# A change to a kernel

A Trainium2 kernel in raw Bass. Each change is traced through the code before it is run; then its result is given, and at the end why.

## The inputs

The reference program's inputs, by name, type and shape:

~~~text
L0_attn_X: float32 [2, 1024, 128]
L0_attn_Wq: float32 [16, 128, 128]
L0_attn_bq: float32 [16, 128]
L0_attn_Wk: float32 [16, 128, 128]
L0_attn_bk: float32 [16, 128]
L0_attn_Wv: float32 [16, 128, 64]
L0_attn_bv: float32 [16, 64]
L0_attn_Wo: float32 [1024, 128]
L0_attn_bo: float32 [128]
L0_attn_gamma: float32 [128]
L0_attn_beta: float32 [128]
L0_attn_lam: float32 []
L0_ffn_index_b: int32 [256]
L0_ffn_index_t: int32 [256]
L0_ffn_sw1: float32 [64, 128]
L0_ffn_sb1: float32 [64]
L0_ffn_sw2: float32 [64, 128]
L0_ffn_sb2: float32 [64]
L0_ffn_sw3: float32 [128, 64]
L0_ffn_sb3: float32 [128]
L0_ffn_s_ln_g: float32 [64]
L0_ffn_s_ln_b: float32 [64]
L0_ffn_sg_w: float32 [1, 128]
L0_ffn_sg_b: float32 [1]
L0_ffn_eg_w: float32 [8, 128]
L0_ffn_eg_b: float32 [8]
L0_ffn_exp_bias: float32 [8]
L0_ffn_ew1: float32 [8, 64, 128]
L0_ffn_eb1: float32 [8, 64]
L0_ffn_ew2: float32 [8, 64, 128]
L0_ffn_eb2: float32 [8, 64]
L0_ffn_ew3: float32 [8, 128, 64]
L0_ffn_eb3: float32 [8, 128]
L0_ffn_sel_ln_g: float32 [64]
L0_ffn_sel_ln_b: float32 [64]
L1_attn_wq_w: float32 [128, 128]
L1_attn_wq_b: float32 [128]
L1_attn_wk_w: float32 [128, 128]
L1_attn_wk_b: float32 [128]
L1_attn_wv_w: float32 [128, 128]
L1_attn_wv_b: float32 [128]
L1_attn_wo_w: float32 [128, 128]
L1_attn_wo_b: float32 [128]
L1_ffn_W_r: float32 [128, 128]
L1_ffn_W_k: float32 [128, 128]
L1_ffn_W_v: float32 [128, 128]
L1_ffn_mu_r: float32 [128]
L1_ffn_mu_k: float32 [128]
~~~

## The kernel

This version passes the check below. Parts that the changes do not touch are left out, as marked.

~~~python
import concourse.bass as bass
from concourse import mybir
from contextlib import ExitStack
F32 = mybir.dt.float32
F16 = mybir.dt.float16
I32 = mybir.dt.int32
ALU = mybir.AluOpType
ACT = mybir.ActivationFunctionType
AX = mybir.AxisListType
B, T, E = 2, 1024, 128
NT = T // 128
TT = B * NT
N = B * T
# ... lines 14 to 17 left out
NX, HE = 8, 64
M = 256
# ... lines 20 to 24 left out
def two_layers(nc, a, out):
    ctx = ExitStack()
    with ctx:
        def sb(name, shape, dt=F32):
            return ctx.enter_context(nc.sbuf_tensor(name, shape, dt))
        def sem(name):
            return ctx.enter_context(nc.semaphore(name))
        PS = ctx.enter_context(nc.psum_tensor("PS", [128, 8, 512], F32))
        OT, MISC = PS[:, 6, :], PS[:, 7, :]
        TRB = PS[:, 6, :]
        x = sb("x", [128, TT, E])
        xT = sb("xT", [128, N])
        t1 = sb("t1", [128, TT, E])
        t2 = sb("t2", [128, TT, E])
        t3 = sb("t3", [128, TT, E])
        yT = sb("yT", [128, N])
        ering = sb("ering", [128, 8, 2, HF])
        eflat = ering[:, :, :, :].rearrange("p a b c -> p (a b c)")
# ... lines 43 to 53 left out
        ident = sb("ident", [128, 128])
        ident16 = sb("ident16", [128, 128], F16)
        ones = sb("ones", [128, 64])
# ... lines 57 to 59 left out
        ew1T = sb("ew1T", [128, NX * HE])
        ew2T = sb("ew2T", [128, NX * HE])
        ew3P = sb("ew3P", [128, NX // 2, E])
        small = sb("small", [128, 320])
        sw3T, gwT = small[0:HE, 0:128], small[:, 128:137]
        sw3B = small[0:HE + 1, 0:128]
# ... lines 66 to 69 left out
        sb12_b = sb("sb12_b", [128, 2 * HE])
        eb1_b = sb("eb1_b", [128, NX * HE])
        eb2_b = sb("eb2_b", [128, NX * HE])
        xb_b = sb("xb_b", [128, NX])
        gb_b = sb("gb_b", [128, 1 + NX])
        wvb_b = sb("wvb_b", [128, E])
        eb9 = sb("eb9", [NX + 1, E])
        cols = sb("cols", [128, 16])
        BO, WOB, MUR, MUK, SLG, SLB, LAM, ZERO, PIDX, OMR, OMK, SEG, SEB = range(13)
        ib_b = sb("ib_b", [128, 2, M], I32)
        icol = sb("icol", [128, 2, 2], I32)
        fb = sb("fb", [128, M])
        fcol = sb("fcol", [128, 2])
# ... lines 83 to 86 left out
        st6 = sb("st6", [128, TT + 2, 6])
        mv = sb("mv", [128, TT + 2, 2])
# ... lines 89 to 92 left out
        rstd = sb("rstd", [128, TT + 2])
        nb = sb("nb", [128, TT])
        wm = sb("wm", [128, 2])
        kw = sb("kw", [128, NX])
        var = sb("var", [128, 2, TT + 2])
# ... lines 98 to 104 left out
        mrow = sb("mrow", [1, N], F16)
        kmask = sb("kmask", [128, TT])
        va = sb("va", [128, TT, E])
        gt = sb("gt", [128, 2, 48])
# ... lines 109 to 115 left out
        E1 = [eflat[:, i * T:i * T + T] for i in range(4)]
        E2 = [eflat[:, (4 + i) * T:(4 + i) * T + T] for i in range(4)]
        PT = [[v.rearrange("p (k q) -> p k q", k=4) for v in pair] for pair in (
            (flat(t2), flat(t3)), (flat(va), acc[:, :, :, :].rearrange("p b s t -> p (b s t)")),
            (r16(16384, 4096).bitcast(F32), r16(20480, 4096).bitcast(F32)))]
        VS = [v.rearrange("p (k c) -> p k c", k=4) for v in (
# ... lines 122 to 132 stand in the diff
        SH, SHh = [upper[:, 1280 + 1024 * i:2304 + 1024 * i].rearrange("p (i h) -> p i h", h=HE) for i in range(2)]
        SE = flat(t3)[:, 0:1024].rearrange("p (i h) -> p i h", h=HE)
        xm = yc[:, 0:M]
        ohT = on[0:NX + 1, 0:M]
        F = osb[:, 0:M].rearrange("p (k c) -> p k c", k=2)
        RB = (osb, rcp)
# ... lines 139 to 142 left out
        QZ = [[t[:, :].bitcast(F16).rearrange("p (g t) -> p g t", g=2) for t in (flat(t1), flat(t2))],
              [r16(16384 + i * 4096, 4096).rearrange("p (g t) -> p g t", g=2) for i in range(2)]]
        hs1 = eflat[:, 2 * HF:3 * HF].bitcast(F16).rearrange("p (i c) -> p i c", i=2)
# ... lines 146 to 174 left out
        s_sub_ok = sem("s_sub_ok")
        s_tr_mm = sem("s_tr_mm")
# ... lines 177 to 192 left out
        s_yt_mm = sem("s_yt_mm")
# ... lines 194 to 199 left out
        s_zt_mm = sem("s_zt_mm")
        s_zt_ev = sem("s_zt_ev")
# ... lines 202 to 206 left out
        s_sel_mm = sem("s_sel_mm")
        s_wm_ok = sem("s_wm_ok")
        s_ln_ok = sem("s_ln_ok")
        s_yn_act = sem("s_yn_act")
        s_x2_act = sem("s_x2_act")
        s_x3_act = sem("s_x3_act")
# ... lines 213 to 218 stand in the diff
        s_gat_mm = sem("s_gat_mm")
        s_gat_ev = sem("s_gat_ev")
        s_m_mm = sem("s_m_mm")
        s_act_a = sem("s_act_a")
        s_act_b = sem("s_act_b")
        s_zs_ok = sem("s_zs_ok")
        s_zst_mm = sem("s_zst_mm")
        s_zst_ev = sem("s_zst_ev")
# ... lines 227 to 288 left out
        def chained(eng, done):
            count = [0]
            def link(ins):
                count[0] += 1
                ins.then_inc(done, 1)
                eng.wait_ge(done, count[0])
            return link
        block = ctx.enter_context(nc.Block())
        last0 = 2 * H0
# ... lines 298 to 312 left out
        def bc(name, n):
            return a[name].rearrange("(o n) -> o n", o=1).to_broadcast([128, n])
# ... lines 315 to 317 left out
        def _(sp):
# ... lines 319 to 321 left out
            def col(i, nme, done, n=128, lo=0):
                sp.dma_start(cols[lo:lo + n, i:i + 1], a[nme].rearrange("(p o) -> p o", o=1)).then_inc(done, 16)
# ... lines 324 to 329 left out
            for k in range(2):
                sp.dma_start(rawf[0:16, 3028 + 128 * k:3156 + 128 * k].rearrange("h (c d) -> h c d", c=2),
                             a["L0_attn_bk"][:, 64 * k:64 * k + 64].unsqueeze(1).to_broadcast([16, 2, 64])).then_inc(s_ld_b, 16)
# ... lines 333 to 335 left out
            sp.dma_start(cols[:, LAM:LAM + 1], a["L0_attn_lam"].rearrange("(o n) -> o n", o=1).to_broadcast([128, 1])).then_inc(s_ld_l0, 16)
            sp.dma_start(wv_s[:, :, :], a["L0_attn_Wv"][0:2].rearrange("h e d -> e h d")).then_inc(s_ld_wv, 16)
            def load_weights():
# ... lines 339 to 347 left out
                sp.dma_start(rawf[:, 2304:2816].rearrange("p (e h) -> p e h", e=NX), a["L0_ffn_ew3"].rearrange("e d h -> d e h")).then_inc(s_ld_w, 16)
                sp.dma_start(rawf[:, 2816:2880], a["L0_ffn_sw3"]).then_inc(s_ld_w, 16)
            def load_rest():
# ... lines 351 to 356 left out
                col(SLG, "L0_ffn_s_ln_g", s_ld_c, HE)
                col(SLB, "L0_ffn_s_ln_b", s_ld_c, HE)
                sp.dma_start(gam_b[:, :], bc("L0_attn_gamma", E)).then_inc(s_ld_c, 16)
                sp.dma_start(bet_b[:, :], bc("L0_attn_beta", E)).then_inc(s_ld_c, 16)
                sp.dma_start(sb12_b[:, 0:HE], bc("L0_ffn_sb1", HE)).then_inc(s_ld_c, 16)
                sp.dma_start(sb12_b[:, HE:2 * HE], bc("L0_ffn_sb2", HE)).then_inc(s_ld_c, 16)
                for row9 in (eb9[8:9, :], small[HE:HE + 1, 0:128]):
                    sp.dma_start(row9, a["L0_ffn_sb3"].rearrange("(o n) -> o n", o=1)).then_inc(s_ld_c, 16)
                for k in range(2):
                    col(SEG, "L0_ffn_sel_ln_g", s_ld_c, HE, HE * k)
                    col(SEB, "L0_ffn_sel_ln_b", s_ld_c, HE, HE * k)
                sp.dma_start(eb1_b[:, :], a["L0_ffn_eb1"].rearrange("e (o h) -> o (e h)", o=1).to_broadcast([128, NX * HE])).then_inc(s_ld_c, 16)
                sp.dma_start(eb2_b[:, :], a["L0_ffn_eb2"].rearrange("e (o h) -> o (e h)", o=1).to_broadcast([128, NX * HE])).then_inc(s_ld_c, 16)
                sp.dma_start(xb_b[:, :], bc("L0_ffn_exp_bias", NX)).then_inc(s_ld_c, 16)
                sp.dma_start(gb_b[:, 0:1], bc("L0_ffn_sg_b", 1)).then_inc(s_ld_c, 16)
                sp.dma_start(gb_b[:, 1:9], bc("L0_ffn_eg_b", NX)).then_inc(s_ld_c, 16)
                sp.dma_start(wvb_b[:, :], bc("L1_attn_wv_b", E)).then_inc(s_ld_c, 16)
                sp.dma_start(eb9[0:NX, :], a["L0_ffn_eb3"]).then_inc(s_ld_c, 16)
                sp.dma_start(ib_b[:, 0, :], bc("L0_ffn_index_b", M)).then_inc(s_ld_c, 16)
                sp.dma_start(ib_b[:, 1, :], bc("L0_ffn_index_t", M)).then_inc(s_ld_c, 16)
# ... lines 377 to 381 left out
            def spread_r(n, half):
# ... lines 383 to 389 left out
                sp.dma_start(RB[n % 2][64 * half:64 * half + 64, :],
                             scr[half:half + 1, :].to_broadcast([64, HF])).then_inc(s_rb_dma[n % 2][half], 16)
# ... lines 392 to 396 left out
            for n in range(-1, last0 + 1):
                h, b = divmod(n, 2)
                own = 0 <= n < last0
# ... lines 400 to 411 left out
                if own and n % 4 == 2 and n + 2 < last0:
# ... lines 413 to 417 left out
                if n + 1 < last0:
                    swap_q(n + 1)
                if n == -1:
                    sp.dma_start(bv_b[:, :], a["L0_attn_bv"].rearrange("h (o d) -> o (h d)", o=1).to_broadcast([128, H0 * D0])).then_inc(s_ld_l0, 16)
# ... lines 422 to 450 left out
            def sums_back1(hf):
# ... lines 452 to 456 left out
                for j in range(4):
                    sp.dma_start(rcp[32 * j:32 * j + 32, :], scr1[j * HF:j * HF + HF].rearrange(
                        "(o q) -> o q", o=1).to_broadcast([32, HF])).then_inc(s_rcp_dma1, 16)
# ... lines 460 to 481 left out
        def _(pool):
            P = nc.gpsimd
            link = chained(pool, s_pool_chain)
            for idt in (ident, ident16):
                link(P.memset(idt[:, :], 0.0))
                P.affine_select(out=idt[:, :], in_=idt[:, :], compare_op=ALU.not_equal, fill=1.0, base=0,
                                pattern=[[-1, 128]], channel_multiplier=1).then_inc(s_ident_ok, 1)
            P.memset(ones[:, :], 1.0).then_inc(s_ones_ok, 1)
            def scale_q(h):
# ... lines 491 to 493 left out
                P.tensor_scalar(wq_s[:, :], wq_raw[:, :], SCALE0, 1.0, ALU.mult, ALU.mult).then_inc(s_wqs_ok, 1)
            def subtract(n, s):
# ... lines 496 to 498 left out
                P.tensor_scalar(e2, e2, rho[:, s:s + 1], 1.0, ALU.mult, ALU.mult).then_inc(s_scl_ok, 1)
                pool.wait_ge(s_scl_ok, q + 1)
                P.tensor_tensor(e1, e1, e2, ALU.subtract).then_inc(s_sub_ok, 1)
# ... lines 502 to 505 left out
            def prepare(n, s):
                if (n, s) == (1, 0):
                    pool.wait_ge(s_ld_c, 16 * N_CONST)
                    link(P.tensor_copy(fi, ib_b[:, :, :]))
                    link(P.tensor_copy(fc, icol[:, :, :]))
                if (n, s) == (1, 1):
                    link(P.tensor_scalar(fb[:, :], fi[:, 0, :], float(T), 1.0, ALU.mult, ALU.mult))
                    link(P.tensor_tensor(fb[:, :], fb[:, :], fi[:, 1, :], ALU.add))
                if (n, s) == (1, 2):
                    link(P.tensor_scalar(fcol[:, :], fc[:, 0, :], float(T), 1.0, ALU.mult, ALU.mult))
                    P.tensor_tensor(fcol[:, :], fcol[:, :], fc[:, 1, :], ALU.add).then_inc(s_idx_ok, 1)
                    pool.wait_ge(s_idx_ok, 1)
                if (n, s) == (1, 3):
                    P.memset(cols[:, ZERO:ZERO + 1], 0.0)
                    link(P.iota(cols[:, PIDX:PIDX + 1], [[0, 1]], base=0, channel_multiplier=1,
                                allow_small_or_imprecise_dtypes=True))
                    pool.wait_ge(s_xt_mm, 4)
                    P.iota(t1[:, :, :].rearrange("p a b -> p (a b)"), [[1, N]], base=0, channel_multiplier=0,
                           allow_small_or_imprecise_dtypes=True).then_inc(s_iota_ok, 1)
                if (n, s) == (1, 5):
                    link(P.memset(row[0:1, :, :], 0.0))
                    for qk in range(2):
                        link(P.tensor_copy(r4(4 * qk)[:, :, :, 0:8],
                                           bias1[0:1, qk, :].rearrange("o (g j d) -> o g j d", g=4, j=4)))
                if (n, s) in ((1, 6), (1, 7)):
                    for qk in range(2):
                        r = s - 5
                        link(P.tensor_copy(r4(4 * qk)[:, :, :, 8 * r:8 * r + 8],
                                           bias1[0:1, qk, :].rearrange("o (g j d) -> o g j d", g=4, j=4)))
                if (n, s) == (2, 0):
                    link(P.memset(r4(0)[:, :, :, 24:25], 1.0))
                    link(P.memset(r4(4)[:, :, :, 25:27], -1.0))
                    signs = row[0:1, 8:10, :].rearrange("o g (j c) -> o g j c", j=4)
                    link(P.memset(signs[:, 0, :, 16:24], -1.0))
                    P.memset(signs[:, 1, :, 8:16], -1.0).then_inc(s_b1_ok, 1)
                if (n, s) == (2, 1):
                    for e in range(NX):
                        P.memset(kw[:, e:e + 1], float(NX - e))
                    link(P.memset(sel[:, :, :], 0.0))
                    for e in range(2):
                        r = slice(HE * e, HE * e + HE)
                        for i in range(4):
                            link(P.tensor_copy(sel[r, i, 2 * i + e:2 * i + e + 1], cols[r, SEB:SEB + 1]))
                    P.tensor_copy(sel[0:HE, 4, 8:9], cols[0:HE, SLB:SLB + 1]).then_inc(s_sel_ok, 1)
                if (n, s) == (2, 3):
                    pool.wait_ge(s_wm_ok, 1)
                    link(P.memset(wqa[:, :, :, :], 0.0))
                if (n, s) in ((2, 4), (2, 5), (2, 6)):
                    for qk in range(2):
                        r = s - 4
                        link(P.tensor_copy(
                            wqa[:, qk, :, :].rearrange("p g (j c) -> p (g j) c", j=4)[:, :, 8 * r:8 * r + 8],
                            wt[:, WQT + qk, :].rearrange("p (h d) -> p h d", d=8)))
                if (n, s) == (2, 7):
                    P.memset(wo1[:, :, :], 0.0).then_inc(s_wqa_ok, 1)
                if (n, s) == (3, 0):
                    link(P.tensor_scalar(gam_b[:, :], gam_b[:, :], OUT_SCALE, 1.0, ALU.mult, ALU.mult))
                    link(P.tensor_scalar(bet_b[:, :], bet_b[:, :], OUT_SCALE, 1.0, ALU.mult, ALU.mult))
                if n == 3 and 1 <= s < 5:
                    pool.wait_ge(s_xn_ok, TT)
                    at = slice(4 * s - 4, 4 * s)
                    P.tensor_tensor(x[:, at, :], x[:, at, :], bet_b[:, :].unsqueeze(1).to_broadcast([128, 4, E]),
                                    ALU.add).then_inc(s_xb_ok, 1)
            scale_q(0)
            for n in range(last0):
                h, b = divmod(n, 2)
                for s in range(8):
                    subtract(n, s)
# ... lines 574 to 581 stand in the diff
                    pool.wait_ge(s_pv1, 30 * (n - 1))
                pool.wait_ge(s_v1_ev, 1)
                P.tensor_copy(vst[:, b, :, :, 0:8], va[:, b * NT:b * NT + NT, 32 * g:32 * g + 32].rearrange(
                    "p k (j d) -> p k j d", j=4)).then_inc(s_stv_ok, 1)
            def weigh1(hf):
                pool.wait_ge(s_rcp_dma1, 64 * (hf + 1))
                if hf > 0:
                    pool.wait_ge(s_y1_mm, hf)
                P.tensor_tensor(on[:, :], osb[:, :], rcp[:, :], ALU.mult).then_inc(s_on1_ok, 1)
            def parts1(hf):
# ... lines 592 to 596 left out
                P.tensor_copy(c4[:, :, 0, :], cmv).then_inc(s_chi1, 1)
                pool.wait_ge(s_chi1, hf + 1)
                P.tensor_tensor(c4[:, :, 1, :], cmv, c4[:, :, 0, :], ALU.subtract).then_inc(s_c_ok1, 1)
            def add_out1(hf):
# ... lines 601 to 605 left out
                P.tensor_tensor(yT[:, at], yT[:, at], yc[:, :], ALU.add).then_inc(s_y1_ok, 1)
# ... lines 607 to 621 left out
            for j in range(3):
                pool.wait_ge(s_om_ok, j + 1)
                at = slice(4 * j, 4 * j + 4)
                P.tensor_tensor(t3[:, at, :], t3[:, at, :], x[:, at, :], ALU.add).then_inc(s_o_ok, 1)
        @block.scalar
        def _(act):
            A = nc.scalar
            roots = [0]
            def root(lo=0, hi=TT):
                roots[0] += 1
                act.wait_ge(s_var_ok, roots[0])
                A.activation(var[:, 1, lo:hi], var[:, 0, lo:hi], ACT.Sqrt).then_inc(s_root_ok, 1)
            def keep_x(i, bank):
                act.wait_ge(s_xt_mm, i + 1)
                A.activation(xT[:, 512 * i:512 * i + 512], PS[:, bank, :], ACT.Copy).then_inc(s_xt_ev, 1)
            def keep_w(i):
                act.wait_ge(s_wprep_mm, i + 1)
                if i == 0:
                    A.activation(sw3T, MISC[0:64, 0:128], ACT.Copy)
                    A.activation(gwT, MISC[:, 128:137], ACT.Copy).then_inc(s_wprep_ev, 1)
# ... lines 642 to 644 left out
                A.activation(dst, MISC, ACT.Copy).then_inc(s_wprep_ev, 1)
            act.wait_ge(s_bias_mm, 1)
            A.activation(bqk[:, :, 0], PS[:, 4, 256:272], ACT.Copy, scale=SCALE0)
            A.activation(bqk[:, :, 1], PS[:, 4, 288:304], ACT.Copy)
            A.activation(bqk[:, :, 2], PS[:, 4, 320:336], ACT.Copy).then_inc(s_bias_ev, 1)
# ... lines 650 to 652 left out
            root(NT, TT)
            def exponent(n, s, p):
# ... lines 655 to 657 left out
                if p == 0:
                    at_least(act, s_tr_mm, 2 * (8 * n + s) - 6)
                A.activation((E1, E2)[p][s % 4], PS[:, bank:bank + 2, :].rearrange("p a b -> p (a b)"), ACT.Exp,
                             bias=nmx[:, 2 * s + p:2 * s + p + 1], scale=1.0,
                             accum_out=sums[:, s, p:p + 1]).then_inc(s_exp, 1)
            def keep_t(n, s, i):
                half = s // 4
                v = 2 * (8 * n + s) + i
                act.wait_ge(s_tr_mm, v + 1)
                if s % 4 == 0 and i == 0:
                    at_least(act, s_pv_mm, n - 1 + half)
                A.activation(PT[(2 * n + half) % 3][i][:, :, (s % 4) * 128:(s % 4) * 128 + 128],
                             TRB.rearrange("p (k q) -> p k q", k=4), ACT.Copy).then_inc(s_tr_ev, 1)
            def high_k(m, part):
# ... lines 672 to 674 left out
                A.activation(KT[m % 2][:, part, 0, :], PS[:, 2, :] if (m, part) == (0, 1) else MISC, ACT.Identity,
                             bias=bqk[:, m // 2, 1 + part:2 + part]).then_inc(s_khi_ok, 1)
            def high_q(m):
                act.wait_ge(s_q_mm, m + 1)
                at_least(act, s_fill, 16 * (m - 1))
                A.activation(QT[m % 2][:, 0, :], PS[:, Q_PAIR:Q_PAIR + 2, :].rearrange("p a b -> p (a b)"),
                             ACT.Identity, bias=bqk[:, m // 2, 0:1]).then_inc(s_qhi_ok, 1)
            for n in range(-1, last0 + 1):
                prv, own, nxt = n >= 1, 0 <= n < last0, n + 1 < last0
                for s in range(8):
# ... lines 685 to 688 left out
                    if s == 2 and n == -1:
# ... lines 690 to 693 left out
                        A.activation(gt[:, 0, 0:1], bqk[:, 0, 0:1], ACT.Exp)
# ... lines 695 to 714 left out
            def shifted(dst, src, lo, done):
                for i in range(lo, lo + NT // 2):
                    ins = A.activation(dst[:, i, :], src(i), ACT.Identity, scale=rstd[:, i:i + 1], bias=nb[:, i:i + 1])
                ins.then_inc(done, 1)
            def zeros(dst):
                act.wait_ge(s_iota_ok, 1)
                return A.activation(dst, cols[:, ZERO:ZERO + 1].to_broadcast([128, 2048]), ACT.Copy)
            def keep_x2(i):
                act.wait_ge(s_x2t_mm, i + 1)
                A.activation(xT[:, 512 * i:512 * i + 512], PS[:, i % 2, :], ACT.Copy).then_inc(s_x2t_ev, 1)
            def keep_z(i):
                act.wait_ge(s_zt_mm, i + 1)
                A.activation(yT[0:64, 512 * i:512 * i + 512], PS[0:64, 2 + i % 2, :], ACT.Identity,
                             scale=cols[0:64, SLG:SLG + 1], bias=cols[0:64, SLB:SLB + 1]).then_inc(s_zt_ev, 1)
            def gate(k):
                act.wait_ge(s_act_a, k)
            for b in range(2):
                lo = NT * b
                root(lo, lo + NT)
# ... lines 734 to 739 stand in the diff
                act.wait_ge(s_ln_ok, 2 * b + 2)
                shifted(va, lambda i: x[:, i, :], lo, s_x2_act)
                if b == 0:
                    keep_x2(0)
                    keep_x2(1)
                    zeros(flat(t2))
            act.wait_ge(s_act_a, 1)
            A.activation(SE[:, 0:NT, :], SH[:, 0:NT, :], ACT.Sigmoid).then_inc(s_act_b, 1)
            act.wait_ge(s_gat_mm, 1)
            A.activation(xm, PS[:, 6, 0:M], ACT.Copy).then_inc(s_gat_ev, 1)
# ... lines 750 to 752 left out
            A.activation(gt[:, :, 0:9], gt[:, :, 0:9], ACT.Sigmoid).then_inc(s_gate_b, 1)
            act.wait_ge(s_gate_a, 2)
            A.activation(gt[:, :, 36:37], gt[:, :, 35:36], ACT.Sigmoid).then_inc(s_gate_b, 1)
            act.wait_ge(s_act_a, 2)
            A.activation(ME[:, :, :, :].rearrange("p k e h -> p (k e h)"), MH[:, :, :, :].rearrange(
                "p k e h -> p (k e h)"), ACT.Sigmoid).then_inc(s_act_b, 1)
            act.wait_ge(s_act_a, 3)
            A.activation(SE[:, NT:TT, :], SH[:, NT:TT, :], ACT.Sigmoid).then_inc(s_act_b, 1)
            keep_z(0)
            keep_z(1)
# ... lines 763 to 775 stand in the diff
            keep_z(3)
            for b in range(2):
                act.wait_ge(s_ln_ok, 5 + b)
                shifted(t3, lambda i: x[:, i, :], NT * b, s_x3_act)
                for i in (2 * b, 2 * b + 1):
                    act.wait_ge(s_x3t_mm, i + 1)
                    A.activation(xT[:, 512 * i:512 * i + 512], PS[:, 4 + i, :], ACT.Copy).then_inc(s_x3t_ev, 1)
            A.activation(gt[:, 0, 0:1], cols[:, ZERO:ZERO + 1], ACT.Exp)
            for i in range(32):
# ... lines 785 to 790 left out
                A.activation(hs1[:, i % 2, :], PS[:, 4 + i % 4, :], ACT.Identity, scale=pcol[:, 8 + qk:9 + qk],
                             bias=pcol[:, 10 + 4 * qk + g:11 + 4 * qk + g]).then_inc(s_p1_x, 1)
            def copy_out1(hf):
# ... lines 794 to 796 left out
                A.activation(osb[:, :], OT, ACT.Copy).then_inc(s_os1_ok, 1)
            def ct_copy1(i):
# ... lines 799 to 801 left out
                A.activation(cts[:, :], CT16[0:8, :], ACT.Copy).then_inc(s_ct_ev1, 1)
            def copy_y1(hf):
                act.wait_ge(s_y1_mm, hf + 1)
                if hf < 4:
                    A.activation(yT[:, hf * HF:hf * HF + HF], MISC, ACT.Identity,
                                 bias=cols[:, WOB:WOB + 1]).then_inc(s_yc1_ok, 1)
# ... lines 808 to 810 left out
                A.activation(yc[:, :], MISC, ACT.Copy).then_inc(s_yc1_ok, 1)
            def open_r(j):
                act.wait_ge(s_r_mm, j + 1)
                A.activation(t1[:, 4 * j:4 * j + 4, :].rearrange("p a b -> p (a b)"), PS[:, BR[j], :],
                             ACT.Sigmoid).then_inc(s_r_ev, 1)
            for n in range(-1, last1 + 1):
                for t in range(32):
# ... lines 818 to 821 left out
                    if 0 <= n < last1:
# ... lines 823 to 827 left out
                        A.activation(ering[:, c % 8, :, :], PS[:, at:at + 2, :], ACT.Exp,
                                     scale=SCALE1).then_inc(s_exps1, 1)
# ... lines 830 to 843 left out
        def _(dve):
            V = nc.vector
            link = chained(dve, s_dve_chain)
            A3 = lambda ap, n: ap.unsqueeze(1).to_broadcast([128, n, ap.shape[1]])
            B3 = lambda ap, w: ap.unsqueeze(2).to_broadcast([128, ap.shape[1], w])
            def stats(tile, lo=0, hi=TT):
                for i in range(lo, hi):
                    ins = V.bn_stats(st6[:, i, :], tile(i))
                link(ins)
                for i in range(lo, hi):
                    ins = V.bn_aggr(mv[:, i, :], st6[:, i, :])
                link(ins)
# ... lines 856 to 864 left out
            def norm_x(lo):
                for i in range(lo, lo + NT):
                    V.tensor_scalar(t1[:, i, :], x[:, i, :], mv[:, i, 0:1], rstd[:, i:i + 1], ALU.subtract,
# ... lines 868 to 873 left out
            stats(lambda i: x[:, i, :], NT, TT)
# ... lines 875 to 877 left out
            def last_tiles(dst, src, lo):
                for i in range(lo + NT // 2, lo + NT):
                    ins = V.tensor_scalar(dst[:, i, :], src(i), mv[:, i, 0:1], rstd[:, i:i + 1], ALU.subtract, ALU.mult)
                return ins
            def weights_of_rows():
                dve.wait_ge(s_idx_ok, 1)
                for k in range(2):
                    ins = V.tensor_scalar(yc[:, k * M:k * M + M], fb[:, :], fcol[:, k:k + 1], None, ALU.is_equal)
                link(ins)
                link(V.reduce_sum(wm[:, :], yc[:, :].rearrange("p (k m) -> p k m", k=2), AX.X))
                V.reciprocal(wm[:, :], wm[:, :]).then_inc(s_wm_ok, 1)
            def constants():
# ... lines 890 to 893 left out
                V.tensor_tensor(eb9[:, :], eb9[:, :], MISC[0:NX + 1, 128:256], ALU.add).then_inc(s_b1_ev, 1)
                for qk in range(2):
                    ins = V.tensor_scalar(pcol[:, 10 + 4 * qk:14 + 4 * qk], pcol[:, 4 * qk:4 * qk + 4],
                                          pcol[:, 8 + qk:9 + qk], None, ALU.mult)
                ins.then_inc(s_pcol_ok, 1)
                V.tensor_scalar(cols[:, OMR:OMR + 1], cols[:, MUR:MUR + 1], -1.0, 1.0, ALU.mult, ALU.add)
                link(V.tensor_scalar(cols[:, OMK:OMK + 1], cols[:, MUK:MUK + 1], -1.0, 1.0, ALU.mult, ALU.add))
# ... lines 901 to 906 left out
            def weigh(n, b, s):
# ... lines 908 to 911 left out
                V.tensor_scalar(rho[:, s:s + 1], sums[:, s, 0:1], rr[:, b, 1, s:s + 1], cols[:, LAM:LAM + 1], ALU.mult,
# ... lines 913 to 930 left out
            def add_out(n):
                at = slice(n % 2 * T, n % 2 * T + T)
                dve.wait_ge(s_y_mm, n + 1)
                if n < 2:
                    dve.wait_ge(s_ld_l0, 48)
                    V.tensor_scalar(yT[:, at], PS[:, Y_PAIR:Y_PAIR + 2, :].rearrange("p a b -> p (a b)"),
                                    cols[:, BO:BO + 1], None, ALU.add).then_inc(s_y_ok, 1)
                    return
                dve.wait_ge(s_y_ok, n - 1)
                V.tensor_tensor(yT[:, at], yT[:, at], PS[:, Y_PAIR:Y_PAIR + 2, :].rearrange("p a b -> p (a b)"),
                                ALU.add).then_inc(s_y_ok, 1)
            def keep_v(v):
# ... lines 943 to 948 left out
                V.tensor_tensor(v_slot(p, b, i), MISC.rearrange("p (k d) -> p k d", k=4),
                                bv_b[:, 128 * p:128 * p + 128].unsqueeze(1).to_broadcast([128, 4, 128]),
                                ALU.add).then_inc(s_v_ev, 1)
            for n in range(-1, last0):
                prv, own, nxt = n >= 1, 0 <= n < last0, n + 1 < last0
                for s in range(8):
# ... lines 955 to 958 left out
                    if s == 0 and 1 <= n <= last0 - 2:
# ... lines 960 to 978 left out
                    if s == 0 and n >= 2:
                        add_out(n - 2)
                    if s == 2 and nxt and own:
                        low_q(n + 1)
                    if (n, s) == (1, 5):
                        weights_of_rows()
                    if (n, s) == (3, 2):
# ... lines 986 to 992 stand in the diff
                shift(lo, hi)
                link(last_tiles(yn, src, lo))
# ... lines 995 to 1001 stand in the diff
                for i in range(lo, hi):
                    ins = V.tensor_scalar(Gm[:, i, :], fb[:, :], float(128 * i), cols[:, PIDX:PIDX + 1], ALU.subtract,
                                          ALU.is_equal)
# ... lines 1005 to 1017 stand in the diff
                link(V.tensor_scalar(r.bitcast(I32), v.bitcast(I32), -0.5, 1597463007.0, ALU.mult, ALU.add))
                for _ in range(3):
                    link(V.tensor_tensor(q, r, r, ALU.mult))
                    link(V.scalar_tensor_tensor(out=q, in0=q, scalar=-0.5, in1=v, op0=ALU.mult, op1=ALU.mult))
                    link(V.scalar_tensor_tensor(out=r, in0=q, scalar=1.5, in1=r, op0=ALU.add, op1=ALU.mult))
            def moments(tile, lo, hi):
                for i in range(lo, hi):
                    ins = V.bn_stats(st6[:, i, :], tile(i))
                link(ins)
                for i in range(lo, hi):
                    ins = V.bn_aggr(mv[:, i, :], st6[:, i, :])
                link(ins)
# ... lines 1030 to 1037 left out
                link(V.tensor_tensor(SHh[:, lo:hi, :], SHh[:, lo:hi, :], SH[:, lo:hi, :], ALU.mult))
            def shared_out(b):
                lo, hi = NT * b, NT * b + NT
                e = SE[:, lo:hi, :]
                dve.wait_ge(s_act_b, (1, 3)[b])
                link(V.tensor_tensor(e, e, SHh[:, lo:hi, :], ALU.mult))
                moments(lambda i: SE[:, i, :], lo, hi)
# ... lines 1045 to 1054 stand in the diff
                            A3(gb_b[:, :], 2), ALU.add).then_inc(s_gate_a, 1)
            dve.wait_ge(s_gate_b, 1)
            link(V.tensor_tensor(gt[:, :, 9:17], gt[:, :, 1:9], A3(xb_b[:, :], 2), ALU.add))
            link(V.reduce_max(gt[:, :, 17:18], gt[:, :, 9:17], AX.X))
            link(V.tensor_tensor(gt[:, :, 18:26], gt[:, :, 9:17], gt[:, :, 17:18].to_broadcast([128, 2, 8]),
                                 ALU.is_equal))
            link(V.tensor_tensor(gt[:, :, 18:26], gt[:, :, 18:26], A3(kw[:, :], 2), ALU.mult))
            link(V.reduce_max(gt[:, :, 17:18], gt[:, :, 18:26], AX.X))
            link(V.tensor_tensor(gt[:, :, 26:34], gt[:, :, 18:26], gt[:, :, 17:18].to_broadcast([128, 2, 8]),
                                 ALU.is_equal))
            link(V.tensor_tensor(gt[:, :, 18:26], gt[:, :, 26:34], gt[:, :, 1:9], ALU.mult))
            link(V.reduce_sum(gt[:, :, 34:35], gt[:, :, 18:26], AX.X))
            V.tensor_tensor(gt[:, :, 35:36], gt[:, :, 34:35], gt[:, :, 0:1], ALU.subtract).then_inc(s_gate_a, 1)
            def e8(v):
                return v.rearrange("p (e c) -> p e c", c=HE)
            sm = PS[:, 2, 0:256].rearrange("p (k c) -> p k c", k=2)
            for k in range(2):
                dve.wait_ge(s_m_mm, 2 + k)
                V.tensor_tensor(MH[:, k, 0:NX, :], e8(PS[:, 4 + k, :]), e8(eb1_b[:, :]), ALU.add)
            dve.wait_ge(s_m_mm, 4)
            V.tensor_tensor(MH[:, :, NX, :], sm[:, :, 0:64], A3(sb12_b[:, 0:64], 2), ALU.add).then_inc(s_act_a, 1)
            for k in range(2):
                dve.wait_ge(s_m_mm, 5 + k)
                V.tensor_tensor(MHh[:, k, 0:NX, :], e8(PS[:, (7, 3)[k], :]), e8(eb2_b[:, :]), ALU.add)
            V.tensor_tensor(MHh[:, :, NX, :], sm[:, :, 64:128], A3(sb12_b[:, 64:128], 2), ALU.add).then_inc(s_m_ev, 1)
            shared_in(1)
            dve.wait_ge(s_m_ev, 1)
            mh, mhh, me = [v.rearrange("p k e h -> p (k e) h") for v in (MH, MHh, ME)]
            link(V.tensor_tensor(mhh, mhh, mh, ALU.mult))
# ... lines 1084 to 1090 stand in the diff
            r9 = rstd[:, :].rearrange("p (k e) -> p k e", k=2)
            link(V.tensor_tensor(r9, r9, gt[:, :, 38:47], ALU.mult))
            link(V.tensor_tensor(me, me, B3(mv[:, :, 0], HE), ALU.subtract))
            V.tensor_tensor(me, me, B3(rstd[:, :], HE), ALU.mult).then_inc(s_zs_ok, 1)
            shared_out(1)
            def add_sum(b, count):
                lo, hi = NT * b, NT * b + NT
                return V.tensor_tensor(x[:, lo:hi, :], x[:, lo:hi, :], PS[:, 2 * b:2 * b + 2, :].rearrange(
                    "p a (i c) -> p (a i) c", c=128), ALU.add)
            dve.wait_ge(s_sh_mm, 1)
            add_sum(0, 1).then_inc(s_t2_ok, 1)
            dve.wait_ge(s_t2_ok, 1)
            for b in range(2):
                dve.wait_ge(s_sc_mm, b + 1)
                link(add_sum(b, 1))
                moments(lambda i: x[:, i, :], NT * b, NT * b + NT)
                shift(NT * b, NT * b + NT)
                last_tiles(t3, lambda i: x[:, i, :], NT * b).then_inc(s_x3_ok, 1)
            dve.wait_ge(s_x3_ok, 2)
            dve.wait_ge(s_x3_act, 2)
            link(V.tensor_scalar(kmask[:, :], t3[:, :, 0], 0.0, None, ALU.not_equal))
            dve.wait_ge(s_x3t_ev, 4)
            V.tensor_scalar(mrow[0:1, :], xT[0:1, :], 0.0, MASKED, ALU.is_equal, ALU.mult).then_inc(s_mr_ok, 1)
            for b in range(2):
                V.tensor_copy(vst[:, b, :, :, 8:32],
                              kmask[:, b * NT:b * NT + NT].unsqueeze(2).unsqueeze(3).to_broadcast([128, NT, 4, 24])
                              ).then_inc(s_msk_ok, 1)
            dve.wait_ge(s_v1_mm, 4)
            link(V.tensor_tensor(va[:, :, :], PS[:, 0:4, :].rearrange("p a (i c) -> p (a i) c", c=128),
                                 A3(wvb_b[:, :], TT), ALU.add))
# ... lines 1121 to 1138 left out
            def norm4(j):
# ... lines 1140 to 1144 left out
                for i in range(4 * j, 4 * j + 4):
                    ins = V.tensor_scalar(t1[:, i, :], x[:, i, :], mv[:, i, 0:1], rstd[:, i:i + 1], ALU.subtract,
                                          ALU.mult)
                ins.then_inc(s_x4_ok, 1)
            def mix(j):
# ... lines 1150 to 1155 left out
                for mu, om, dst, done in ((MUK, OMK, flat(t3), s_xk_ok), (MUR, OMR, flat(va), s_xr_ok)):
                    link(V.tensor_scalar(dst[:, lo:hi], xT[:, lo:hi], cols[:, mu:mu + 1], None, ALU.mult))
                    V.scalar_tensor_tensor(out=dst[:, first:hi], in0=xT[:, first - 1:hi - 1], scalar=cols[:, om:om + 1],
                                           in1=dst[:, first:hi], op0=ALU.mult, op1=ALU.add).then_inc(done, 1)
            def square(j):
                at = slice(HF * j, HF * j + HF)
                dve.wait_ge(s_k_mm, j + 1)
                link(V.tensor_scalar(yT[:, at], PS[:, BK[j], :], 0.0, None, ALU.max))
                V.tensor_tensor(yT[:, at], yT[:, at], yT[:, at], ALU.mult).then_inc(s_k2_ok, 1)
            def open_o(j):
# ... lines 1166 to 1168 left out
                ins = V.tensor_tensor(t3[:, at, :], t1[:, at, :], PS[:, BO4[j], :].rearrange("p (i c) -> p i c", c=128),
                                      ALU.mult)
                if j < 3:
                    ins.then_inc(s_om_ok, 1)
                    return
                link(ins)
# ... lines 1175 to 1213 left out
        def _(pe):
            MM = nc.tensor.matmul
            TR = nc.tensor.transpose
            pe.wait_ge(s_ident_ok, 2)
            pe.wait_ge(s_ld_b, 48)
            TR(PS[:, 4, 256:272], rawf[0:16, 2900:3028], ident[0:16, 0:16])
            TR(PS[:, 4, 288:304], rawf[0:16, 3028:3156], ident[0:16, 0:16])
            TR(PS[:, 4, 320:336], rawf[0:16, 3156:3284], ident[0:16, 0:16]).then_inc(s_bias_mm, 1)
            def turn_x(i, bank):
                for k in range(4):
                    pe.wait_ge(s_xn_ok, 4 * i + k + 1)
                    mm = TR(PS[:, bank, k * 128:k * 128 + 128], t1[:, 4 * i + k, :], ident[:, :])
                mm.then_inc(s_xt_mm, 1)
            def turn_w(i):
                if i == 0:
                    pe.wait_ge(s_ld_w, 16 * N_W)
                    pe.wait_ge(s_klo_ok, 4)
                    TR(MISC[0:64, 0:128], rawf[:, 2816:2880], ident[:, :])
                    TR(MISC[:, 128:137], rawf[0:9, 1024:1152], ident[0:9, 0:9]).then_inc(s_wprep_mm, 1)
                    return
                pe.wait_ge(s_wprep_ev, i)
                for j in range(4):
                    at = 128 * ([0, 1, 2, 3], [4, 5, 6, 7], [9, 10, 11, 12], [13, 14, 15, 16], [18, 19, 20, 21])[i - 1][j]
                    mm = TR(MISC[:, 128 * j:128 * j + 128], rawf[:, at:at + 128], ident[:, :])
# ... lines 1238 to 1241 left out
            def scores(n, s, p):
# ... lines 1243 to 1256 left out
                elif v == 7 and n + 1 < last0:
# ... lines 1258 to 1269 left out
            def turn(n, s, i):
                if i == 0:
                    pe.wait_ge(s_sub_ok, 8 * n + s + 1)
                at_least(pe, s_tr_ev, 2 * (8 * n + s) + i)
                for j in range(4):
                    k = 4 * i + j
                    mm = TR(TRB[:, j * 128:j * 128 + 128], E1[s % 4][:, k * 128:k * 128 + 128], ident[:, :])
                mm.then_inc(s_tr_mm, 1)
# ... lines 1278 to 1289 left out
            def to_out(n):
                pe.wait_ge(s_on_ok, n + 1)
                pe.wait_ge(s_ld_wo, 32 * (n // 2 + 1))
                pe.wait_ge(s_exp, min(16 * (n + 2) - 1, 16 * last0))
                if n == last0 - 1:
# ... lines 1295 to 1340 left out
            def turn_y(b):
                pe.wait_ge(s_y_ok, last0 - 1 + b)
                pe.wait_ge(s_exp, 16 * last0)
                for i in range(NT * b, NT * b + NT):
                    mm = TR(tile_of(4 * b)(i), tok(yT, i), ident[:, :])
                    if i % 4 == 3:
                        mm.then_inc(s_yt_mm, 1)
# ... lines 1348 to 1350 left out
            for n in range(-1, last0 + 1):
                prv, own, nxt = n >= 1, 0 <= n < last0, n + 1 < last0
                for s in range(8):
# ... lines 1354 to 1385 left out
                    if s == 7 and 0 <= n <= last0 - 3:
# ... lines 1387 to 1399 left out
                    if (n, s) == (3, 2):
                        pe.wait_ge(s_klo_ok, 2 * (n + 2))
                        pe.wait_ge(s_b1_ok, 1)
                        for i in range(10):
                            mm = MM(MISC[:, i:i + 1], row[0:1, i, :], ones[0:1, 0:1], start=True, stop=True)
                        mm.then_inc(s_b1_mm, 1)
                        pe.wait_ge(s_sel_ok, 1)
                        for i in range(4):
                            MM(MISC[0:NX + 1, 128:256], sel[:, i, :], ew3P[:, i, :], start=(i == 0), stop=False)
                        MM(MISC[0:NX + 1, 128:256], sel[0:HE, 4, :], sw3T, start=False, stop=True).then_inc(s_sel_mm, 1)
                    if n == last0 and s == 2:
                        turn_y(0)
            to_out(last0 - 1)
            def turn_x2(b):
# ... lines 1414 to 1416 left out
                for i in range(NT * b, NT * b + NT):
                    mm = TR(tile_of(0)(i), va[:, i, :], ident[:, :])
                    if i % 4 == 3:
                        mm.then_inc(s_x2t_mm, 1)
            def gather(b):
                pe.wait_ge(s_gm_ok, b + 1)
                pe.wait_ge(s_tr_ev, 16 * last0)
                pe.wait_ge(s_x2_ok, b + 1)
                pe.wait_ge(s_x2_act, b + 1)
                for i in range(NT * b, NT * b + NT):
                    mm = MM(PS[:, 6, 0:M], va[:, i, :], Gm[:, i, :], start=(i == 0), stop=(i == TT - 1))
                if b == 1:
                    mm.then_inc(s_gat_mm, 1)
            def shared_h(b):
                pe.wait_ge(s_x2t_ev, 2 * b + 2)
                pe.wait_ge(s_y_ok, last0)
                for i in range(NT * b, NT * b + NT):
                    mm = MM(tile_of((2, 0)[b])(i), tok(xT, i), wt[:, SW12T, :], start=True, stop=True)
                mm.then_inc(s_h_mm, 1)
            def turn_z(b):
                pe.wait_ge(s_z_ok, b + 1)
                pe.wait_ge(s_m_ev, 1)
                at_least(pe, s_zt_ev, 2 * b)
                for i in range(NT * b, NT * b + NT):
# ... lines 1441 to 1448 stand in the diff
            turn_x2(1)
            pe.wait_ge(s_gat_ev, 1)
            for k in range(2):
                mm = MM(PS[:, 6, M + 9 * k:M + 9 * k + 9], tok(xm, k), gwT, start=True, stop=True)
            mm.then_inc(s_m_mm, 1)
            for k in range(2):
# ... lines 1455 to 1460 left out
                MM(PS[:, (7, 3)[k], :], tok(xm, k), ew2T[:, :], start=True, stop=True).then_inc(s_m_mm, 1)
            shared_h(1)
            turn_z(0)
            pe.wait_ge(s_zt_ev, 2)
            pe.wait_ge(s_h_ev, 2)
            pe.wait_ge(s_one_ok, 1)
# ... lines 1467 to 1472 stand in the diff
                    at = i % 2 * 256 + k * 128
                    mm = TR(PS[:, 4 + i // 2, at:at + 128], ME[:, k, 2 * i:2 * i + 2, :].rearrange("p e h -> p (e h)"),
                            ident[:, :])
# ... lines 1476 to 1483 stand in the diff
            for k in range(2):
                dst = PS[:, 6, k * 128:k * 128 + 128]
                at = slice(k * 128, k * 128 + 128)
                for i in range(4):
                    MM(dst, zsT[:, i, at], ew3P[:, i, :], start=(i == 0), stop=False)
# ... lines 1489 to 1495 stand in the diff
            for i in range(NT):
# ... lines 1497 to 1502 stand in the diff
                for k in range(2):
                    mm = MM(tile_of(2)(i), tok(G2[:, k, :], i), F[:, k, :], start=False, stop=(k == 1))
            mm.then_inc(s_sc_mm, 1)
            for b in range(2):
                pe.wait_ge(s_x3_ok, b + 1)
                pe.wait_ge(s_x3_act, b + 1)
                for i in range(NT * b, NT * b + NT):
                    mm = TR(tile_of(4 + 2 * b)(i), t3[:, i, :], ident[:, :])
# ... lines 1511 to 1515 left out
            def tiles(done, op):
                for i in range(TT):
# ... lines 1518 to 1581 left out
            def spread1(hf):
                pe.wait_ge(s_c_ok1, hf + 1)
                for q in range(4):
                    mm = TR(MISC.bitcast(F16)[0:8, q * 128:q * 128 + 128], c16[:, 8 * q:8 * q + 8], ident16[:, :])
# ... lines 1586 to 1596 left out
            def turn_z1(j):
# ... lines 1598 to 1604 left out
                four(BZ[j], s_z1t_mm, lambda to, i: TR(to, tok(yT, 4 * j + i), ident[:, :]))
            def turn_x4(j):
# ... lines 1607 to 1609 left out
                four(BX[j], s_x4t_mm, lambda to, i: TR(to, t1[:, 4 * j + i, :], ident[:, :]))
# ... lines 1611 to 1617 left out
            def mul_o(j):
# ... lines 1619 to 1621 left out
                four(BO4[j], s_o_mm, lambda to, i: MM(to, tok(yT, 4 * j + i), wt[:, WVV, :], start=True, stop=True))
# ... lines 1623 to 1696 left out
~~~

## The check

Each version is built for the chip and then run in the instruction-level simulator with its race detector on. The run must end, and the outputs must be finite and agree with the reference within bounds. A version can fail by a data race, a semaphore race, a deadlock, NaN or inf, wrong values, a read of memory that it has not written, or a refusal by the build. The simulator fills memory that was never written with NaN and refuses most reads of bytes that still belong to an earlier tile.

## Change 1, to the kernel above

~~~diff
--- before.py
+++ after.py
@@ -122,11 +122,11 @@
             vslot[:, 0:4, :].rearrange("p k c -> p (k c)"), vslot[:, 4:8, :].rearrange("p k c -> p (k c)"),
             r16(12288, 1024).bitcast(F32), r16(13312, 1024).bitcast(F32), r16(14336, 1024).bitcast(F32))]
         rawf = r16(16384, 8192).bitcast(F32)
-        Gm = eflat[:, 0:4096].rearrange("p (i m) -> p i m", m=M)
         G2 = eflat[:, 4096:8192].rearrange("p (k n) -> p k n", n=N)
         yn = acc[:, :, :, :].rearrange("p b s (k c) -> p (b s k) c", c=E)
         lower, upper = r16(0, 8192).bitcast(F32), r16(8192, 8192).bitcast(F32)
-        MH, MHh, ME = [lower[:, 1152 * i:1152 * i + 1152].rearrange("p (k e h) -> p k e h", k=2, e=NX + 1)
+        Gm = lower.rearrange("p (i m) -> p i m", m=M)
+        MH, MHh, ME = [eflat[:, 1152 * i:1152 * i + 1152].rearrange("p (k e h) -> p k e h", k=2, e=NX + 1)
                        for i in range(3)]
         zsT = upper[:, 0:1024].rearrange("p (i m) -> p i m", m=M)
         zmT = upper[0:HE, 1024:1280]
@@ -213,6 +213,8 @@
         s_gm_ok = sem("s_gm_ok")
         s_g2_ok = sem("s_g2_ok")
         s_one_ok = sem("s_one_ok")
+        s_oh_ok = sem("s_oh_ok")
+        s_oh_mm = sem("s_oh_mm")
         s_m_ev = sem("s_m_ev")
         s_t2_ok = sem("s_t2_ok")
         s_f_ok = sem("s_f_ok")
@@ -574,8 +576,6 @@
                     prepare(n, s)
                     if s == 6 and b == 0 and h + 1 < H0:
                         scale_q(h + 1)
-            pool.wait_ge(s_yt_mm, 4)
-            P.memset(yT[HE:HE + 1, :], 1.0).then_inc(s_one_ok, 1)
             def keep_v1(n):
                 g, b = divmod(n, 2)
                 if n >= 2:
@@ -734,6 +734,9 @@
                 act.wait_ge(s_ln_ok, 2 * b + 1)
                 shifted(yn, tile_of(4 * b), lo, s_yn_act)
                 if b == 1:
+                    act.wait_ge(s_yt_mm, 4)
+                    A.activation(yT[HE:HE + 1, :], cols[HE:HE + 1, ZERO:ZERO + 1].to_broadcast([1, N]), ACT.Identity,
+                                 scale=1.0, bias=ones[HE:HE + 1, 0:1]).then_inc(s_one_ok, 1)
                     act.wait_ge(s_pv_mm, last0)
                     zeros(rawf[:, 0:2048])
                 root(lo, lo + NT)
@@ -763,13 +766,15 @@
             act.wait_ge(s_g2_ok, 1)
             zeros(flat(t1))
             zeros(rawf[:, 2048:4096]).then_inc(s_zero_ok, 1)
+            act.wait_ge(s_oh_mm, 1)
+            A.activation(ohT, PS[0:NX + 1, 7, M:2 * M], ACT.Copy)
             for i in range(2):
                 act.wait_ge(s_zst_mm, i + 1)
                 A.activation(zsT[:, 2 * i:2 * i + 2, :].rearrange("p i m -> p (i m)"), PS[:, 4 + i, :], ACT.Identity,
                              scale=cols[:, SEG:SEG + 1], bias=0.0).then_inc(s_zst_ev, 1)
             act.wait_ge(s_zst_mm, 3)
-            A.activation(zmT, PS[0:HE, 7, 0:M], ACT.Identity, scale=cols[0:HE, SLG:SLG + 1], bias=0.0)
-            A.activation(ohT, PS[0:NX + 1, 7, M:2 * M], ACT.Copy).then_inc(s_zst_ev, 1)
+            A.activation(zmT, PS[0:HE, 2, 0:M], ACT.Identity, scale=cols[0:HE, SLG:SLG + 1],
+                         bias=0.0).then_inc(s_zst_ev, 1)
             act.wait_ge(s_eo_mm, 1)
             A.activation(F.rearrange("p k c -> p (k c)"), PS[:, 6, 0:M], ACT.Copy).then_inc(s_f_ok, 1)
             keep_z(2)
@@ -986,7 +991,7 @@
                         constants()
             weigh(last0 - 1, 1, 7)
             add_out(last0 - 2)
-            def add_y(b):
+            def sum_y(b):
                 lo, hi, src = NT * b, NT * b + NT, tile_of(4 * b)
                 dve.wait_ge(s_yt_mm, 2 * b + 2)
                 stats(src, lo, hi)
@@ -995,7 +1000,11 @@
                 dve.wait_ge(s_yn_act, b + 1)
                 link(V.tensor_tensor(yn[:, lo:hi, :], yn[:, lo:hi, :], A3(gam_b[:, :], NT), ALU.mult))
                 link(V.tensor_tensor(x[:, lo:hi, :], x[:, lo:hi, :], yn[:, lo:hi, :], ALU.add))
+            def norm_sum(b):
+                lo, hi = NT * b, NT * b + NT
                 stats(lambda i: x[:, i, :], lo, hi)
+                if b == 0:
+                    add_out(last0 - 1)
                 shift(lo, hi)
                 last_tiles(va, lambda i: x[:, i, :], lo).then_inc(s_x2_ok, 1)
             def one_hot(lo, hi):
@@ -1005,13 +1014,18 @@
                 ins.then_inc(s_gm_ok, 1)
             dve.wait_ge(s_xb_ok, 4)
             dve.wait_ge(s_iota_ok, 1)
-            add_y(0)
+            one_hot(0, NT)
+            one_hot(NT, TT)
+            dve.wait_ge(s_sub_ok, 8 * last0)
+            for k in range(2):
+                ins = V.tensor_scalar(G2[:, k, :], t1[:, :, :].rearrange("p a b -> p (a b)"), fcol[:, k:k + 1], None,
+                                      ALU.is_equal)
+            ins.then_inc(s_g2_ok, 1)
+            sum_y(0)
             normalise(last0 - 1)
-            dve.wait_ge(s_tr_mm, 16 * last0)
-            one_hot(0, NT)
-            add_out(last0 - 1)
-            one_hot(NT, TT)
-            add_y(1)
+            norm_sum(0)
+            sum_y(1)
+            norm_sum(1)
             def inverse(lo, hi):
                 v, r, q = var[:, 0, lo:hi], rstd[:, lo:hi], var[:, 1, lo:hi]
                 link(V.tensor_scalar(v, mv[:, lo:hi, 1], EPS, None, ALU.add))
@@ -1045,10 +1059,6 @@
                 link(V.tensor_tensor(e, e, B3(mv[:, lo:hi, 0], HE), ALU.subtract))
                 V.tensor_tensor(e, e, B3(rstd[:, lo:hi], HE), ALU.mult).then_inc(s_z_ok, 1)
             shared_in(0)
-            for k in range(2):
-                ins = V.tensor_scalar(G2[:, k, :], t1[:, :, :].rearrange("p a b -> p (a b)"), fcol[:, k:k + 1], None,
-                                      ALU.is_equal)
-            ins.then_inc(s_g2_ok, 1)
             shared_out(0)
             dve.wait_ge(s_m_mm, 1)
             V.tensor_tensor(gt[:, :, 0:9], PS[:, 6, M:M + 18].rearrange("p (k c) -> p k c", c=9),
@@ -1084,7 +1094,8 @@
             dve.wait_ge(s_gate_b, 2)
             link(V.tensor_tensor(gt[:, :, 37:38], gt[:, :, 36:37], wm[:, :].unsqueeze(2), ALU.mult))
             V.tensor_tensor(gt[:, :, 38:46], gt[:, :, 26:34], gt[:, :, 37:38].to_broadcast([128, 2, 8]), ALU.mult)
-            link(V.tensor_scalar(gt[:, :, 46:47], gt[:, :, 37:38], -1.0, None, ALU.mult))
+            V.tensor_scalar(gt[:, :, 46:47], gt[:, :, 37:38], -1.0, None, ALU.mult).then_inc(s_oh_ok, 1)
+            dve.wait_ge(s_oh_ok, 1)
             dve.wait_ge(s_act_b, 2)
             link(V.tensor_tensor(me, me, mhh, ALU.mult))
             moments(lambda i: me[:, i, :], 0, 2 * NX + 2)
@@ -1441,8 +1452,8 @@
                     mm = TR(tile_of(2)(i)[0:64, :], SE[:, i, :], ident[:, :])
                     if i % 4 == 3:
                         mm.then_inc(s_zt_mm, 1)
+            turn_y(1)
             turn_x2(0)
-            turn_y(1)
             gather(0)
             shared_h(0)
             gather(1)
@@ -1467,6 +1478,10 @@
             for i in range(NT):
                 mm = MM(tile_of(0)(i), yT[0:HE + 1, i * 128:i * 128 + 128], sw3B, start=True, stop=True)
             mm.then_inc(s_sh_mm, 1)
+            pe.wait_ge(s_oh_ok, 1)
+            for k in range(2):
+                mm = TR(PS[0:NX + 1, 7, M + k * 128:M + k * 128 + 128], gt[:, k, 38:47], ident[:, :])
+            mm.then_inc(s_oh_mm, 1)
             pe.wait_ge(s_zs_ok, 1)
             for i in range(4):
                 for k in range(2):
@@ -1476,8 +1491,7 @@
                 if i % 2 == 1:
                     mm.then_inc(s_zst_mm, 1)
             for k in range(2):
-                TR(PS[0:HE, 7, k * 128:k * 128 + 128], ME[:, k, NX, :], ident[:, :])
-                mm = TR(PS[0:NX + 1, 7, M + k * 128:M + k * 128 + 128], gt[:, k, 38:47], ident[:, :])
+                mm = TR(PS[0:HE, 2, k * 128:k * 128 + 128], ME[:, k, NX, :], ident[:, :])
             mm.then_inc(s_zst_mm, 1)
             pe.wait_ge(s_zst_ev, 3)
             pe.wait_ge(s_gate_b, 1)
@@ -1489,7 +1503,6 @@
                 MM(dst, zmT[:, at], sw3T, start=False, stop=False)
                 mm = MM(dst, ohT[:, at], eb9[:, :], start=False, stop=True)
             mm.then_inc(s_eo_mm, 1)
-            turn_z(1)
             pe.wait_ge(s_g2_ok, 1)
             pe.wait_ge(s_t2_ok, 1)
             pe.wait_ge(s_f_ok, 1)
@@ -1497,6 +1510,7 @@
                 for k in range(2):
                     mm = MM(tile_of(0)(i), tok(G2[:, k, :], i), F[:, k, :], start=(k == 0), stop=(k == 1))
             mm.then_inc(s_sc_mm, 1)
+            turn_z(1)
             pe.wait_ge(s_zt_ev, 4)
             for i in range(NT, TT):
                 MM(tile_of(2)(i), yT[0:HE + 1, i * 128:i * 128 + 128], sw3B, start=True, stop=False)
~~~

### Trace

1. Hunks in order.
   - Views: `Gm` moves from `eflat[:, 0:4096]` to `lower`; `MH, MHh, ME` move from `lower` to `eflat` columns 0..3456.
   - Semaphores `s_oh_ok` and `s_oh_mm` are added.
   - Pool loses its `s_yt_mm` wait and the memset of `yT[64:65]`; ACT gains an Identity on that row, incrementing `s_one_ok`.
   - ACT copies `ohT` earlier, after `s_oh_mm`; `zmT` is read from bank 2, not 7.
   - DVE: `add_y` splits into `sum_y` and `norm_sum`; `add_out(last0 - 1)` moves inside `norm_sum(0)`; both `one_hot` calls and G2 move ahead; the `s_tr_mm` wait goes, an `s_sub_ok` wait comes.
   - The `gt` column 46 write increments `s_oh_ok`.
   - PE: `turn_y(1)` goes before `turn_x2(0)`; the `gt` transposes go early; `zmT` transposes go to bank 2; `turn_z(1)` goes after the first `s_sc_mm`.

2. Shapes of the moved views. `lower` is `r16(0, 8192).bitcast(F32)`, 4096 floats, and `Gm` needs 16*256 = 4096. Three blocks of 1152 end at 3456, below G2's start at 4096. `Gm` is named after `lower`. All fit.

3. Does `Gm` overwrite something live in `lower`? The names other than MH that sit in `r16` 0..8192 are in omitted lines. VS starts at 12288 and PT[2] at 16384, so neither overlaps. If QT and KT are there, their last readers are the score matmuls. The DVE issues `one_hot` after `weigh(last0 - 1, 1, 7)`, which reads `sums[:, 7, 0:1]` and a reciprocal `rr` for the same s. Those come from the accumulators of the last `exponent` calls, which read the finished scores. The waits inside `weigh` are not shown, but its operands require the final exponentials, so the last score matmuls precede `Gm`. Its other inputs, `fb` and PIDX, are covered by the earlier `s_idx_ok` wait in `weights_of_rows` and by `dve.wait_ge(s_iota_ok, 1)`.

4. G2 over E2. E2 slots fill columns 4096..8191. Their last reader is Pool's `P.tensor_tensor(e1, e1, e2, ALU.subtract).then_inc(s_sub_ok, 1)`, eight per n. `dve.wait_ge(s_sub_ok, 8 * last0)` waits for all of them. PE's `turn` reads only E1. t1 holds the iota, and ACT's `zeros(flat(t1))` still follows `s_g2_ok`. That ordering is direct.

5. MH over E1: the DVE wait on `s_tr_mm` is gone, so what keeps MH off E1 while PE transposes it? MH is first written after `dve.wait_ge(s_m_mm, 2)`. On PE that increment comes after the whole attention loop and `gather`, and the Trainium skill's tensor engine page says matmuls start and complete in program order. `gather` itself also waits for `s_tr_ev` 16*last0. E1's Pool writes precede its transposes. MHh waits `s_m_mm` 5 and up; ME is written by ACT after `s_act_a` 2, which the DVE raises after `s_m_mm` 4. Layer 1's `hs1` (in the same eflat) follows the ME transposes by many waits, `s_zst_mm` 3 on ACT among them. Closed.

6. Cycle check around `add_out(last0 - 1)`. DVE: `sum_y(0)` waits `s_yt_mm` 2. PE's `turn_y(0)` needs `s_y_ok` at last0-1, given by `add_out(last0 - 2)` already issued. DVE then runs `normalise(last0 - 1)`, letting PE run `to_out(last0 - 1)`. `norm_sum(0)` does stats, then `add_out` (`s_y_mm` last0), then `shift`. PE's `turn_y(1)` needs `s_y_ok` last0, now met, and comes before `turn_x2(0)`. ACT at b=0 does both roots and shifts, then `keep_x2(0)`, which waits on `turn_x2(0)`; PE gets there without ACT's later work. DVE's `sum_y(1)` needs `s_yt_mm` 4. ACT at b=1 waits `s_ln_ok` 3 from `sum_y(1)`. No instruction waits on its own successor.

7. Banks of that order. `turn_y(0)` uses `tile_of(0)`, `turn_y(1)` `tile_of(4)`, `turn_x2` `tile_of(0)`. From `keep_x2` and `PS[:, 4 + i, :]` in the x3 copies, `tile_of(b)` spans two banks: 0,1 and 4,5. `turn_y(1)` needs the last `add_out` finished and all exponentials done. Whether `turn_x2`'s omitted first lines wait is unseen, but its operand va comes from `s_x2_ok`/`s_x2_act`, after the y tiles of banks 0,1 are read. The order holds.

8. The new ACT row. `yT[64:65, :]` takes 0*1.0 + ones = 1. Input, bias and output all start at partition 64; an Identity with a per-partition bias is the form the engine page gives. ZERO and `ones` are Pool memsets. ACT passed `s_iota_ok` in `zeros(flat(t2))` at b=0, and Pool issued both memsets well before that iota, with linked waits between. `ones` precedes it by many Pool instructions and each core works its own partitions in order. `act.wait_ge(s_yt_mm, 4)` orders the row after PE's last transpose of yT, hence after the last `add_out`. `keep_z` writes only rows 0:64, and PE waits `s_one_ok` 1. Does Pool lose an order it needed from `s_yt_mm`? Its next work, `keep_v1`, waits on `s_v1_ev`, far later.

9. Early ohT. DVE: `gt[38:46]`, then `gt[46]` incrementing `s_oh_ok`; the DVE is strict FIFO, so the increment covers both, and `dve.wait_ge(s_oh_ok, 1)` replaces the link without disturbing the chain's count. PE transposes [128, 9] into bank 7 columns 256..511. Bank 7 was last read by `MHh` (k=0), before `s_m_ev`, which `turn_z(0)` waited on. ACT reads it after `s_oh_mm` and writes `on[0:9, 0:256]`, whose old readers in `to_out` lie earlier on PE. The copy carries no increment, but three later increments of `s_zst_ev` on the FIFO ACT queue cover it before PE's `s_zst_ev` 3.

10. Could `s_oh_mm` hang ACT? `s_oh_ok` needs `s_gate_b` 2, which ACT gave before `keep_z(0)`. PE's shared matmuls before it need `s_zt_ev` 2, `s_h_ev` 2, `s_one_ok`; ACT gives its part of these before the wait. No cycle.

11. zmT in bank 2. Sm in bank 2 is read before `s_m_ev`; `keep_z(0)` reads before `s_zt_ev` 2, which PE waits on. ACT reads zmT after `s_zst_mm` 3, and PE waits `s_zst_ev` 3 before anything else in bank 2. PE writes banks 4,5 before these transposes and bank 6 only after that wait, so no shared bank.

12. Late `turn_z(1)`. PE needs `s_t2_ok`, `s_f_ok` first. DVE's `shared_out(1)` (`s_z_ok` 2) precedes `s_t2_ok`; ACT gives F before `keep_z(2)`. After `s_sc_mm` 1 the DVE reads banks 0,1 while PE writes 2,3. `keep_z(2)` and `keep_z(3)` then meet `s_zt_ev` 4 and release the second half. ACT reaches `s_ln_ok` 5 afterwards, which the DVE gives after `s_sc_mm` 1. This runs through.

13. Two more semaphores against the 256 on the core, of which some are reserved: the full list is omitted and no total can be formed; the printed names fill roughly one line each over some 140 lines.

14. Forecast: no fault was found. The riskiest new access is `Gm` in `lower` before `s_sub_ok`; it closes through the final sums read by `weigh(last0 - 1, 1, 7)`. The residue is the hidden aliasing of `r16` 0..8192 and the omitted waits. A pass is expected; a data race there would be the likeliest failure.

Verdict before the run: it passes the check (chance of passing: 83 in 100).

### Result

The version failed with a data race.

~~~text
RaceCondition: Single-core race (core 0)
WRITE(t3) without proper synchronization with prior op READ(t3) which is PE instruction #6201, but this WRITE is only synchronized with PE instructions through #6200.
Prior Instruction I-18489 :  PE Matmult wait:S[s_zt_ev]>=2 out=[dt.float32@PS_set+1024:[[4096, 64], [1, 128]]] in=[dt.float32@ident_set:[[128, 128], [1, 128]], dt.float32@t3_set+512:[[2048, 128], [1, 64]]] start_tensor_calc=True stop_tensor_calc=True is_transpose=True tile_size=(128, 64) tile_position=(0, 0) 
Current Instruction I-9291 : DVE TensorScalarPtr out=[dt.float32@t3_set+512:[[2048, 128], [1, 128]]] in=[dt.float32@x_set+512:[[2048, 128], [1, 128]], dt.float32@mv_set+8:[[36, 128], [1, 1]], dt.float32@rstd_set+4:[[18, 128], [1, 1]]] op0=AluOpType.subtract reverse0=False op1=AluOpType.mult reverse1=False apply_transpose=False is_tensor_scalar_addr=False is_scalar_tensor_tensor=False is_tensor_tensor_scan=False negate_second_output=False 
~~~

## Trying a fix

The WRITE is DVE's `last_tiles(t3, ...)` for b=0: NT is 8, so it writes tiles 4 to 7, t3 columns 512 to 1023, and the message's `t3_set+512` is tile 4. The READ, PE #6201, is the first transpose of `turn_z(1)`: `SE` views t3 at 64 columns per tile, so `SE[:, 8, :]` starts at 512 too. DVE's `s_sc_mm` 1 reaches only #6200. The change moved `turn_z(1)` behind that increment; before, the increment covered it. While `SE` views `t3`, a repair must hold this write until all eight transposes end. `s_zt_mm` 4 says so directly, and waiting there keeps the new PE order. ACT's t3 writes already follow `keep_z(2)` and `keep_z(3)`, which wait for 3 and 4, so they need nothing.

~~~diff
--- before.py
+++ after.py
@@ -1117,4 +1117,5 @@
                 moments(lambda i: x[:, i, :], NT * b, NT * b + NT)
                 shift(NT * b, NT * b + NT)
+                dve.wait_ge(s_zt_mm, 4)
                 last_tiles(t3, lambda i: x[:, i, :], NT * b).then_inc(s_x3_ok, 1)
             dve.wait_ge(s_x3_ok, 2)
~~~

`turn_z` raises `s_zt_mm` twice per call, so 4 marks the end of the last SE transpose. No cycle is visible: `turn_z(1)` needs `s_z_ok` 2, `s_m_ev` 1 and `s_zt_ev` 2, all given before DVE's new wait, and PE needs `s_x3_ok` only later. At b=1 the wait is already met. The remaining risk is a second fault in layer 1, where the moved views meet omitted accesses; it looks small. Chance of passing: 88 in 100.

The patched version passed the check.

The pass confirms that DVE's write to tiles 4 to 7 of `t3` lacked this order; the patched version was not run on a chip. The wait cures the fault and gives up only the overlap of that write with `turn_z(1)`; at b=1 it adds nothing. Putting `turn_z(1)` back in front of the first `s_sc_mm` increment would also restore the order, but would take back that part of the change.

## Why change 1 failed

The rule that decides the case is the code's and the message's: a wait on a PE semaphore whose increment sits on a matmul or transpose covers PE work up to the increment it counted, not later work. In the passing kernel `dve.wait_ge(s_sc_mm, b + 1)` protected the inputs of `turn_z(1)` without naming them, because those transposes stood ahead of the increment.

A run on a chip could go wrong. The Trainium skill's architecture overview calls unsynchronized access by two engines a real hazard. The DVE does its sum, moments and shift before this write, but no wait makes sure that PE has finished its reads by then (not run).

The trace in hindsight. Step 12 went wrong. It followed the moved `turn_z(1)` through its waits and its PSUM output, "the DVE reads banks 0,1 while PE writes 2,3", and concluded "This runs through." It treated PSUM as the only memory at stake, and never asked where the input `SE[:, i, :]` lives or who overwrites it next. Two printed lines answer that: `SE = flat(t3)[:, 0:1024]` and `last_tiles(t3, lambda i: x[:, i, :], NT * b).then_inc(s_x3_ok, 1)`. The step even noted that the DVE runs on after `s_sc_mm` 1 while PE is in `turn_z(1)`.

Step 14 then named the hidden `r16` aliasing as the residue, although the fault lay in a printed alias of `t3`. Step 3's "VS starts at 12288" also went beyond the print, without bearing on this fault: that holds for the three `r16` slots, while the first two are slices of `vslot`, whose place is not printed.

To carry over. When a block of reads is moved past a semaphore increment, list every wait on that increment. Check whether the waiter, or work ordered only through it, then overwrites the block's SBUF inputs, through aliased views too, or touches its output, with no other wait that covers the block.
